# A change to a kernel

A Trainium2 kernel in raw Bass. Each change is traced through the code before it is run; then its result is given, and at the end why.

## The inputs

From the reference program:

~~~python
kernel_name = 'mk_decoder_preln_d1_seqx_r4_96f840'
~~~

The reference program's inputs, by name, type and shape:

~~~text
x: float32 [4, 512, 512]
itok_BxS_13_99985: int32 [4, 512]
ctx_2048: float32 [4, 512, 512]
L0_attn_Wr: float32 [512, 512]
L0_attn_br: float32 [512]
L0_attn_Wk: float32 [512, 512]
L0_attn_bk: float32 [512]
L0_attn_Wv: float32 [512, 512]
L0_attn_bv: float32 [512]
L0_attn_Wg: float32 [512, 512]
L0_attn_bg: float32 [512]
L0_attn_Wo: float32 [512, 512]
L0_attn_bo: float32 [512]
L0_attn_ln_g: float32 [512]
L0_attn_ln_b: float32 [512]
L0_attn_maa_k: float32 [512]
L0_attn_maa_v: float32 [512]
L0_attn_maa_r: float32 [512]
L0_attn_maa_g: float32 [512]
L0_attn_time_decay: float32 [32]
L0_attn_time_faaaa: float32 [32]
L0_ffn_w_fc: float32 [2048, 512]
L0_ffn_w_proj: float32 [512, 2048]
~~~

## The kernel

This version passes the check below. Parts that the changes do not touch are left out, as marked.

~~~python
import math
from contextlib import ExitStack
import numpy as np
import concourse.bass as bass
from concourse import mybir
F32 = mybir.dt.float32
F32R = mybir.dt.float32r
I32 = mybir.dt.int32
I8 = mybir.dt.int8
U32 = mybir.dt.uint32
ALU = mybir.AluOpType
ACT = mybir.ActivationFunctionType
X = mybir.AxisListType.X
ds = bass.ds
P = 128
B, T, C = 4, 512, 512
H, N = 32, 16
Q = 64
NCH = T // Q
G = C // P
TT = T // P
NT = B * TT
E = 4
# ... lines 24 to 32 left out
SHRINKS = np.linspace(0.4, 1.0, 16).astype(np.float32)[10:]
NS = len(SHRINKS)
# ... lines 35 to 40 stand in the diff
    pass
def bc(ap, *shape):
    return ap.to_broadcast([P, *shape])
def allocate(nc, ctx):
    k = Shared()
    def sb(name, shape, dt=F32):
        return ctx.enter_context(nc.sbuf_tensor(name, [P, *shape], dt))
# ... lines 48 to 57 left out
    k.W = [ctx.enter_context(nc.psum_tensor(f"work{i}", [P, 512], F32)) for i in range(4)]
    k.A = [ctx.enter_context(nc.psum_tensor(f"scores{i}", [P, 512], F32)) for i in range(4)]
    def dram(name, shape, dt=F32):
        return nc.dram_tensor(name, shape, dt).ap()
    k.rkvg = dram("rkvg", [4, B, G, P, T])
# ... lines 63 to 65 left out
    k.fc_deq = dram("fc_deq", [HID, C])
    k.proj_deq = dram("proj_deq", [C, HID])
    return k
def allocate_time_mix(nc, ctx, k):
    def sb(name, shape, dt=F32):
        return ctx.enter_context(nc.sbuf_tensor(name, [P, *shape], dt))
    k.wb = sb("wb", [G, Q])
    k.wkv = sb("wkv", [H, N])
# ... lines 74 to 79 stand in the diff
    def __init__(self, nc, ctx):
        def sem(kind):
            return ctx.enter_context(nc.semaphore("q_" + kind))
        self.w_loaded0, self.w_loaded1, self.stored, self.consts = sem("w_loaded0"), sem("w_loaded1"), sem("stored"), sem("consts")
        self.base_step, self.scaled, self.a_ready, self.t_ready = sem("base_step"), sem("scaled"), sem("a_ready"), sem("t_ready")
        self.d_ready, self.sq_ready, self.err_ready = sem("d_ready"), sem("sq_ready"), sem("err_ready")
# ... lines 86 to 98 stand in the diff
        self.d = [sb(f"d{i}", [qb, BLK]) for i in range(2)]
        if y_of is None:
            self.y = sb("y", [qb, BLK])
        self.err, self.cand = sb("err", [NS, qb]), sb("cand", [NS, qb])
        self.base = [sb(f"base{i}", [qb]) for i in range(2)]
        self.rbase = [sb(f"rbase{i}", [qb]) for i in range(2)]
        self.amax, self.least, self.pick = sb("amax", [qb]), sb("least", [qb]), sb("pick", [qb])
        self.scale, self.rscale = sb("scale", [qb]), sb("rscale", [qb])
    def signals(self, s):
        self.w_loaded0, self.w_loaded1, self.stored, self.consts = s.w_loaded0, s.w_loaded1, s.stored, s.consts
# ... lines 109 to 113 left out
    def magnitudes(self, j):
# ... lines 115 to 128 left out
    def store(self, sp, dst, n):
        sp.wait_ge(self.deq_ready, n + 1 + self.DEQ)
        sp.dma_start(dst, self.out(n).rearrange("p b e -> p (b e)")).then_inc(self.stored, 16)
# ... lines 132 to 169 left out
    def round_clip(self, dve, n):
        v = self.nc.vector
        dve.wait_ge(self.y_ready, n + 1 + self.Y)
        v.tensor_scalar(self.out(n), self.out(n), float(QMAX), -float(QMAX), ALU.min, ALU.max).then_inc(self.rounded, 1)
        dve.wait_ge(self.rounded, 2 * n + 1)
        v.tensor_scalar(self.out(n), self.out(n), MAGIC, MAGIC, ALU.add, ALU.subtract).then_inc(self.rounded, 1)
# ... lines 176 to 192 left out
    def to_base(self, pool, n, j):
# ... lines 194 to 196 left out
        self.nc.gpsimd.tensor_tensor(self.magnitudes(j), self.w[j][:], bc(self.rbase[j][:].unsqueeze(2), self.blocks, BLK), ALU.mult).then_inc(self.scaled, 1)
    def to_grid(self, pool, n, j):
        pool.wait_ge(self.pick_step, 6 * n + 6 + self.PICK)
        if self.y_of is None:
            pool.wait_ge(self.stored, 16 * n + self.STORED)
        self.nc.gpsimd.tensor_tensor(self.out(n), self.w[j][:], bc(self.rscale[:].unsqueeze(2), self.blocks, BLK), ALU.mult).then_inc(self.y_ready, 1)
    def from_grid(self, pool, n):
        pool.wait_ge(self.rounded, 2 * n + 2)
        self.nc.gpsimd.tensor_tensor(self.out(n), self.out(n), bc(self.scale[:].unsqueeze(2), self.blocks, BLK), ALU.mult).then_inc(self.deq_ready, 1)
PROJ_NEXT = [("q_base", 2), ("ln",), ("tr",), ("xt",), ("xx",), ("mix", 4), ("mix", 5), ("q_mag", 2)]
PROJ_FIRST = [("ln",), ("tr",), ("xt",), ("xx",), ("weights",), ("mix", 4), ("mix", 5), ("q_base", 2), ("q_mag", 2)]
PROJ_STEPS = [
    ("proj", 0), ("q_shrink", 0, 0), ("mix", 2), ("q_shrink", 0, 1), ("evac", 0, 0), ("q_shrink", 0, 2), ("proj", 1), ("mix", 3),
    ("evac", 0, 1), ("q_shrink", 0, 3), ("ln",), ("evac", 1, 0), ("q_shrink", 0, 4),
    ("evac", 1, 1), ("q_shrink", 0, 5), ("tr",), ("proj", 2), ("xt",), ("q_base", 1), ("q_pick", 0), ("q_grid", 0),
    ("q_mag", 1), ("xx",), ("mix", 4), ("q_round", 0), ("q_shrink", 1, 0), ("evac", 2, 0), ("q_deq", 0), ("proj", 3),
    ("q_shrink", 1, 1), ("evac", 2, 1), ("q_shrink", 1, 2), ("mix", 5), ("evac", 3, 0), ("q_shrink", 1, 3),
# ... lines 214 to 229 stand in the diff
        head_of, lam_of = sb("head_of", [8]), sb("lam_of", [G, 8])
        tok = sb("tok", [P], I32, p=NT)
# ... lines 232 to 234 left out
        onehot, prefix, slot_e = sb("onehot", [E, NT]), sb("prefix", [E, NT]), sb("slot_e", [E, NT])
        ones16 = sb("ones16", [NT])
        counts = sb("counts", [2, E])
# ... lines 238 to 273 stand in the diff
                sp.wait_ge(xT_filled, 4 * b + 4)
                sp.dma_start(xt[:], x_v[ds(b, 1)].rearrange("o p t c -> p (o t) c")).then_inc(x_loaded, 16)
            def load_w(i):
                sp.dma_start(w_nat[i][:], weights[i].rearrange("(g p) i -> p g i", p=P)).then_inc(w_in[i], 16)
            def load_tile(b, j):
                q.load(sp, w_v[ds(2 * b + j, 1)].rearrange("o p x -> p (o x)"), 2 * b + j, j)
            def zero_rows(b):
                sp.dma_start(sorted_v[ds(b, 1)].rearrange("o p t d -> p (o t) d"),
                             zeros[:].unsqueeze(1).to_broadcast([P, SLOT_TILES // B, C])).then_inc(zeroed, 16)
            def store(b, m):
# ... lines 284 to 290 stand in the diff
                store(b, 0)
                store(b, 1)
                if more:
                    load_tile(b + 1, 0)
# ... lines 295 to 304 stand in the diff
                load_w(i)
            load_tile(0, 0)
# ... lines 307 to 309 left out
            sp.wait_ge(zeros_ready, 1)
# ... lines 311 to 319 stand in the diff
        def _(pool):
# ... lines 321 to 355 left out
            g.memset(xT[:, :, 0:1], 0.0).then_inc(xT_zero, 1)
# ... lines 357 to 364 stand in the diff
                        q.to_base(pool, 2 * b + arg[0], arg[0] % 2)
                    elif step == "q_grid":
                        q.to_grid(pool, 2 * b + arg[0], arg[0])
                    elif step == "q_deq":
# ... lines 369 to 374 left out
        def _(act):
            s = nc.scalar
            def weight_copies(lo, hi):
                for u in range(lo, hi):
                    w, ic = divmod(u, G)
                    dst = wo if w == 4 else wt[w]
                    act.wait_ge(wt_filled, u + 1)
                    s.activation(dst[:, ic, :], k.W[u % 4][:], ACT.Copy).then_inc(wt_done, 1)
            def steps(b, script):
                for step, *arg in script:
# ... lines 385 to 388 left out
                    elif step == "ln":
                        act.wait_ge(stat_step, 9 * b + 9 + 9)
                        s.activation(std[:], mv[:, :, 1], ACT.Sqrt, bias=k.eps[:, 0:1]).then_inc(std_ready, 1)
                    elif step == "xt":
                        for ic in range(G):
                            act.wait_ge(xT_filled, 4 * b + 4 + ic + 1 + 4)
                            act.wait_ge(mixed, 16 * b + 16 + 16)
# ... lines 396 to 407 stand in the diff
            act.dma_start(lam_all[:], a["time_decay"].partition_broadcast(P)).then_inc(heads_in, 16)
            act.dma_start(u_all[:], a["time_faaaa"].partition_broadcast(P)).then_inc(heads_in, 16)
            act.sem_inc(proj_filled, 16)
            act.sem_inc(proj_done, 8)
# ... lines 412 to 422 left out
                s.activation(k.wm[:, hp, :], dpos[:], ACT.Exp, scale=lam_pair[:, hp:hp + 1]).then_inc(tables, 1)
# ... lines 424 to 430 stand in the diff
            done = [0]
# ... lines 432 to 536 left out
        def _(pe):
            t = nc.tensor
            def weight_transposes(lo, hi):
                for u in range(lo, hi):
                    w, ic = divmod(u, G)
                    if ic == 0:
                        pe.wait_ge(w_in[w], 16)
                    if u >= 4:
                        pe.wait_ge(wt_done, u - 3)
                    for oc in range(G):
                        if w == 2:
                            m = t.matmul(k.W[u % 4][:, P * oc:P * oc + P], w_nat[w][:, oc, P * ic:P * ic + P],
                                         centre[:], start=True, stop=True)
                        else:
                            m = t.transpose(k.W[u % 4][:, P * oc:P * oc + P], w_nat[w][:, oc, P * ic:P * ic + P], k.ident[:])
                    m.then_inc(wt_filled, 1)
            def steps(b, script):
                for step, *arg in script:
                    if step == "tr":
                        pe.wait_ge(xn_ready, 4 * b + 4 + 4)
                        for ic in range(G):
                            if not (isinstance(b, int) and b < 0):
                                pe.wait_ge(proj_done, 16 * b + 4 + ic + 1 + 8)
                            for tt in range(TT):
                                m = t.transpose(k.A[ic][:, P * tt:P * tt + P], xt[:, tt, P * ic:P * ic + P], k.ident[:])
                            m.then_inc(xT_filled, 1)
                    elif step == "weights":
# ... lines 564 to 569 stand in the diff
                        banks = (k.W, k.A)[m % 2]
                        for oc in range(G):
                            pe.wait_ge(proj_done, 16 * b + 4 * m - 8 + oc + 1 + 8)
                            if m == 3 and not (isinstance(b, int) and b == B - 1):
                                pe.wait_ge(xT_ready, 4 * b + 4 + oc + 1)
# ... lines 575 to 577 left out
                            mm.then_inc(proj_filled, 1)
            pe.sem_inc(xT_filled, 4)
            pe.wait_ge(const_step, N_CONST)
            pe.wait_ge(eid_ready, 1)
            t.transpose(k.W[2][:, 0:NT], eid_row[:], k.ident[0:NT, 0:NT]).then_inc(small_mm, 1)
            pe.wait_ge(vecs_in, 16 * 10)
            t.transpose(k.W[3][:, 0:10 * G], vecs[:], k.ident[0:10 * G, 0:10 * G]).then_inc(small_mm, 1)
            pe.wait_ge(tot_ready, 1)
            t.matmul(k.W[1][:, 0:E], tri[:], tiles[:], start=True, stop=True).then_inc(small_mm, 1)
            t.matmul(k.W[1][:, E:2 * E], ones[:], tiles[:], start=True, stop=True).then_inc(small_mm, 1)
            pe.wait_ge(cols_ready, 1)
            t.matmul(k.W[0][:, 0:G], centre[:], k.cols[:, BV, :], start=True, stop=True).then_inc(small_mm, 1)
            steps(-1, PROJ_FIRST)
            pe.wait_ge(wt_done, WO)
# ... lines 592 to 600 stand in the diff
        ahead = word.endswith("+")
        name = word.rstrip("+")
        kind = name.rstrip("0123456789_")
# ... lines 604 to 614 stand in the diff
    sqr1_1 ysq2 kbd1+ vbd1+ pos1_3 sqr1_2 ysq3 turn0 grstd2 turn1 pos1_4 turn2 grstd3 turn3 mag0+ sqr1_3 turn4 sqr1_4 pos1_5
    vn0+ kbd2+ sqr1_5 pos0_0+ pos0_1+ uT0+ sqr0_0+ vn1+ pos0_2+ sqr0_1+ kbd3+ pos0_3+ vbd2+ pos0_4+ rstd turn5 turn6 turn7
# ... lines 617 to 623 stand in the diff
    err0_5+ zn0+ gated0+ sums0_4+ kn3+ sums0_5+ attm3_0+ pick0+
""")
PE_ORDER = order("""
    sc3 vT3 var1 u3 y2 kT0+ y3 turn0 var2 sc0+ var3 turn1 turn2 turn3 turn4 vT0+ sc1+ wo0 u0+ vT1+ wo1 wo2 kT1+ wo3 turn5
# ... lines 628 to 638 stand in the diff
            return ctx.enter_context(nc.semaphore("at_" + name))
        rkv, gate = two("u_rkv", [3, T]), two("u_gate", [T])
        rw = two("rw", [T])
        def part(zone, i, n):
            return zone[:, n * i:n * i + n]
        rm = [part(zone_hi, i, 4 * T).rearrange("p (j c t) -> p j c t", j=4, c=NCH) for i in range(2)]
        attm = [part(zone_hi, 2 + i, 4 * T).rearrange("p (c j t) -> p c j t", c=NCH, j=4) for i in range(2)]
        kbd = [part(zone_lo, i, 2 * T).rearrange("p (c a t) -> p c a t", c=NCH, a=2) for i in range(2)]
# ... lines 647 to 659 stand in the diff
        kn_filled, kn_ready, vn_filled, vn_ready = sem("kn_filled"), sem("kn_ready"), sem("vn_filled"), sem("vn_ready")
        u_filled, u_ready, scanned = sem("u_filled"), sem("u_ready"), sem("scanned")
        y_filled, yc_ready, sq_ready, var_filled, gvar_ln, grstd = sem("y_filled"), sem("yc_ready"), sem("sq_ready"), sem("var_filled"), sem("gvar_ln"), sem("grstd")
        zn_ready, gated = sem("zn_ready"), sem("gated")
        wo_filled, x_loaded, xb_ready, x1_ready, x1_stored = sem("wo_filled"), sem("x_loaded"), sem("xb_ready"), sem("x1_ready"), sem("x1_stored")
        stat_step, var_ln, rstd_ready, h_ready, slots_now = sem("stat_step"), sem("var_ln"), sem("rstd_ready"), sem("h_ready"), sem("slots_now")
        turned, at_hi_ready, at_lo_ready = sem("turned"), sem("at_hi_ready"), sem("at_lo_ready")
        rows_left = sem("rows_left")
        x_v = a["x"].rearrange("b (t p) c -> b p t c", p=P)
        x1_v = k.x1.rearrange("(b t p) c -> b p t c", b=B, p=P)
# ... lines 670 to 676 stand in the diff
        def at_place(t, u):
# ... lines 678 to 682 left out
        def bank_of(kind, g, x=0):
            return k.W[ring[(kind, g, x)] % 4]
        def program(eng, script, step):
            for kind, i, ahead in script:
                if ahead:
                    step(-1, 0, kind, i)
            with eng.Fori(0, B - 1) as b:
                for kind, i, ahead in script:
                    step(b, b + 1 if ahead else b, kind, i)
# ... lines 692 to 722 stand in the diff
                    done(sp, x1_stored, 16 * b)
                    sp.sem_inc(passed, 1)
                    sp.dma_start(xb[:], x_v[ds(b, 1)].rearrange("o p t c -> p (o t) c")).then_inc(x_loaded, 16)
                elif kind == "st_x":
                    done(sp, x1_ready, 4 * b + 4)
# ... lines 728 to 734 stand in the diff
                sp.dma_start(raw(4 * i, 4), fc_v[i]).then_inc(fc_in[i], 16)
            done(sp, x1_stored, 16 * B)
            sp.wait_ge(q.stored, 16 * 4 * B + q.STORED)
        @block.gpsimd
        def _(pool):
            g_ = nc.gpsimd
            def step(body, b, kind, i):
                g = i[0] if i else 0
                U, p = 4 * b + g, g % 2
                n = N0 + 2 * b + g
                if kind == "rw":
                    pool.wait_ge(loaded[p], 48 * (2 * b + g // 2 + 1))
                    done(pool, y_filled, U - 1)
                    g_.tensor_tensor(rw[p][:].rearrange("p (c t) -> p c t", t=Q), rkv[p][:, 0, :].rearrange("p (c t) -> p c t", t=Q),
                                     bc(k.wb[:, g:g + 1, :], NCH, Q), ALU.mult).then_inc(rw_ready, 1)
                elif kind == "tobase":
                    q.to_base(pool, n, i[0])
                elif kind == "grid":
                    q.to_grid(pool, n, i[0])
                elif kind == "deq":
                    q.from_grid(pool, n)
                elif kind == "xbias":
                    pool.wait_ge(x_loaded, 16 * b + 16)
                    g_.tensor_tensor(xb[:], xb[:], k.bo[:].unsqueeze(1).to_broadcast([P, TT, C]), ALU.add).then_inc(xb_ready, 1)
                elif kind == "scat":
                    g_.tensor_copy(slot_now[:], k.slot[:, ds(4 * b, 4)]).then_inc(slots_now, 1)
                    pool.wait_ge(slots_now, 5 * b + 1)
                    for t in range(TT):
                        done(pool, h_ready, 4 * b + t + 1)
                        if t:
                            pool.wait_ge(slots_now, 5 * b + t + 1)
# ... lines 766 to 771 stand in the diff
            pool.sem_inc(rows_left, EARLIER)
            pool.sem_inc(rw_ready, EARLIER)
            program(pool, POOL_ORDER, step)
        @block.scalar
        def _(act):
            s = nc.scalar
            for x in (kbd_ready, vbd_ready, vn_ready, u_ready, yc_ready, sq_ready, gvar_ln, grstd):
                act.sem_inc(x, EARLIER)
            s.preload_act_table_set("natural_log_exp_and_others")
            def step(body, b, kind, i):
# ... lines 782 to 784 left out
                if kind == "turn":
                    if last(body):
# ... lines 787 to 789 left out
                        s.activation(at_place(at_hi, u), four(k.A[u % 4]), ACT.Copy).then_inc(at_hi_ready, 1)
# ... lines 791 to 820 left out
                elif kind == "ysq":
                    done(act, y_filled, U + 1)
                    done(act, gated, U - 1)
                    s.activation(yc[p][:], bank_of("y", g)[:], ACT.Copy).then_inc(yc_ready, 1)
                    done(act, var_filled, U)
                    s.activation(sq[:], bank_of("y", g)[:], ACT.Square).then_inc(sq_ready, 1)
                elif kind == "grstd":
                    done(act, var_filled, U + 1)
                    done(act, zn_ready, U)
                    s.activation(grstd_t[:], bank_of("var", g)[:], ACT.Ln, bias=k.eps[:, 1:2]).then_inc(gvar_ln, 1)
                    done(act, gvar_ln, U + 1)
                    s.activation(grstd_t[:], grstd_t[:], ACT.Exp, scale=-0.5).then_inc(grstd, 1)
                elif kind == "rstd":
                    act.wait_ge(stat_step, 9 * b + 9)
                    s.activation(ln_var[:], mv[:, :, 1], ACT.Ln, bias=k.eps[:, 0:1]).then_inc(var_ln, 1)
                    act.wait_ge(var_ln, b + 1)
                    done(act, h_ready, 4 * b)
                    s.activation(rstd[:], ln_var[:], ACT.Exp, scale=-0.5).then_inc(rstd_ready, 1)
            program(act, ACT_ORDER, step)
# ... lines 840 to 847 stand in the diff
                g = i[0] if i else 0
                U, p = 4 * b + g, g % 2
                n = N0 + 2 * b + g
                if kind == "turn":
                    if last(body):
                        u = i[0]
# ... lines 854 to 859 stand in the diff
                    q.difference(dve, n, g, i[1])
# ... lines 861 to 901 left out
                    v.tensor_tensor(xb[:, t, :], bank_of("wo", 0, t)[:], xb[:, t, :], ALU.add).then_inc(x1_ready, 1)
# ... lines 903 to 917 left out
        def _(pe):
# ... lines 919 to 925 left out
            def bank(body, kind, g, x=0):
                at = ring[(kind, g, x)]
# ... lines 928 to 940 left out
            def step(body, b, kind, i):
# ... lines 942 to 991 left out
                elif kind == "var":
                    w = bank(body, "var", g)
                    done(pe, sq_ready, U + 1)
                    t_.matmul(w[:], k.j16[:], sq[:], start=True, stop=True).then_inc(var_filled, 1)
                elif kind == "turn":
                    if last(body):
                        u = i[0]
                        pe.wait_ge(raw_in, 16 * E)
# ... lines 1000 to 1006 left out
                elif kind == "wo":
                    t = i[0]
                    done(pe, gated, 4 * b + 4)
                    w = bank(body, "wo", 0, t)
                    tok = slice(P * t, P * t + P)
# ... lines 1012 to 1017 stand in the diff
    for kind, i, ahead in PE_ORDER:
        if kind in ("kT", "vT"):
            uses += [({"kT": "kn", "vT": "vn"}[kind], i[0], x, ahead) for x in range(2)]
        elif kind in ("u", "y", "var"):
            uses.append((kind, i[0], 0, ahead))
        elif kind == "wo":
            uses.append((kind, 0, i[0], ahead))
    assert len(uses) % 4 == 0
    return uses
# ... lines 1027 to 1033 stand in the diff
""")
SEARCH_ACT = order("""
    gap mag pos0 gap pos1 gap sqr0 pos2 gap sqr1 pos3 gap sqr2 pos4 gap sqr3 pos5 gap sqr4 gap sqr5
""")
def search_steps(script, gap):
    out = []
    for n in reversed(range(B)):
        at = SEARCH_PERIOD * n
        for kind, i, _ in script:
# ... lines 1043 to 1047 left out
def experts(nc, k, at_hi, at_lo, fc_hi, fc_lo, raw, raw_t, w_proj, signals, fc_in, pj_in, scattered):
    ctx = ExitStack()
    with ctx:
        def two(name, shape, dt=F32):
            return [ctx.enter_context(nc.sbuf_tensor(f"{name}{i}", [P, *shape], dt)) for i in range(2)]
        def sem(name):
            return ctx.enter_context(nc.semaphore("ex_" + name))
        N0 = 4 * B
        hn, gu, yo = two("ex_h", [C]), two("ex_gu", [C]), two("ex_y", [C])
        hh, hl, gh, gl = two("ex_hT_hi", [4, P], F32R), two("ex_hT_lo", [4, P], F32R), two("ex_guT_hi", [4, P], F32R), two("ex_guT_lo", [4, P], F32R)
        loaded, stored = [sem(f"loaded{i}") for i in range(2)], [sem(f"stored{i}") for i in range(2)]
        fc_filled, fc_hi_ready, fc_lo_ready = sem("fc_filled"), sem("fc_hi_ready"), sem("fc_lo_ready")
# ... lines 1060 to 1066 stand in the diff
        early_banks = [k.A[3], k.A[2], k.A[1], k.A[0], k.W[3], k.W[2]]
        h_v = k.h_sorted.rearrange("(t p) d -> t p d", p=P)
# ... lines 1069 to 1077 left out
        block = ctx.enter_context(nc.Block())
        @block.sync
        def _(sp):
# ... lines 1081 to 1084 left out
            sp.wait_ge(scattered, 64 * B)
# ... lines 1086 to 1109 left out
        def _(pool):
# ... lines 1111 to 1118 left out
        def _(pe):
# ... lines 1120 to 1172 left out
        def _(act):
# ... lines 1174 to 1185 left out
            def search(gap):
# ... lines 1187 to 1218 left out
        def _(dve):
# ... lines 1220 to 1228 left out
            def search(gap):
# ... lines 1230 to 1257 left out
FT = FB // P
NBLK = B * T // FB
LAG = 2
def ffn(nc, k, out, fc_hi, fc_lo, pj_hi, pj_lo, raw_t, raw_at, pj_in):
    ctx = ExitStack()
    with ctx:
        def sb(name, shape, dt=F32):
            return ctx.enter_context(nc.sbuf_tensor("ff_" + name, [P, *shape], dt))
        def sem(name):
            return ctx.enter_context(nc.semaphore("ff_" + name))
        xs = [sb(f"x{i}", [FT, C]) for i in range(2)]
        yg = sb("y", [FT, C])
        place = [raw_at]
        def late(name, shape, dt=F32):
            at = place[0]
# ... lines 1273 to 1278 left out
        stats, mv, std, rstd, pause = sb("stats", [FT, 6]), sb("mv", [FT, 2]), sb("std", [FT]), sb("rstd", [FT]), sb("pause", [1])
        x_in, x_out, y_in = [sem(f"x_in{i}") for i in range(2)], [sem(f"x_out{i}") for i in range(2)], sem("y_in")
# ... lines 1281 to 1294 left out
        block = ctx.enter_context(nc.Block())
        @block.sync
        def _(sp):
# ... lines 1298 to 1309 left out
        def _(pool):
# ... lines 1311 to 1318 left out
        def _(act):
# ... lines 1320 to 1354 left out
        def _(dve):
# ... lines 1356 to 1419 left out
        def _(pe):
# ... lines 1421 to 1428 left out
            def proj(g):
# ... lines 1430 to 1481 left out
def decoder_block(nc, a, out):
    with ExitStack() as ctx:
        k = allocate(nc, ctx)
# ... lines 1485 to 1508 stand in the diff
                experts(nc, k, at_hi, at_lo, fc_hi, fc_lo, raw, raw_t, a["w_proj"], signals, fc_in, pj_in, scattered)
            pj_hi, pj_lo = (part.enter_context(nc.sbuf_tensor(n, [P, HC, C], F32R)) for n in ("pj_hi", "pj_lo"))
            ffn(nc, k, out, fc_hi, fc_lo, pj_hi, pj_lo, raw_t, raw_at, pj_in)
_NAMES = {"x": "x", "tok": "itok_BxS_13_99985", "ctx": "ctx_2048", "w_fc": "L0_ffn_w_fc", "w_proj": "L0_ffn_w_proj"}
# ... lines 1513 to 1528 left out
~~~

## The check

Each version is built for the chip and then run in the instruction-level simulator with its race detector on. The run must end, and the outputs must be finite and agree with the reference within bounds. A version can fail by a data race, a semaphore race, a deadlock, NaN or inf, wrong values, a read of memory that it has not written, or a refusal by the build. The simulator fills memory that was never written with NaN and refuses most reads of bytes that still belong to an earlier tile.

## Change 1, to the kernel above

~~~diff
--- before.py
+++ after.py
@@ -35,6 +35,7 @@
 QW = 1024
 ROW_AT = 640
 ROW_EX = HID - 2 * ROW_AT
+RAW_BYTES = 16 * 512 * 4
 TINY = 1e-8
 BIG_LAM = 1e30
 class Shared:
@@ -74,6 +75,14 @@
     k.wm = sb("wm", [H // 2, Q])
     k.scan_w = sb("scan_w", [G, 32, NCH - 1])
     k.bo = sb("bo_rows", [C])
+class Area:
+    def __init__(self, nc, at, size):
+        self.nc, self.at, self.end = nc, at, at + size
+    def place(self, name, shape, dt=F32, p=P):
+        t = self.nc.alloc_sbuf_tensor_at(name, [p, *shape], dt, offset=self.at)
+        self.at += -(-math.prod(shape) * (1 if dt == I8 else 4) // 32) * 32
+        assert self.at <= self.end, name
+        return t
 VEC_NAMES = ["br", "bk", "bv", "bg", "ln_g", "ln_b", "maa_r", "maa_k", "maa_v", "maa_g"]
 BR, BK, BV, BG, LNG, LNB, MAA = 0, 1, 2, 3, 4, 5, 6
 class QuantSignals:
@@ -86,13 +95,13 @@
         self.pick_step, self.y_ready, self.rounded, self.deq_ready = sem("pick_step"), sem("y_ready"), sem("rounded"), sem("deq_ready")
 class Quant:
     D, ERR, Y, DEQ, PICK, STORED = 2, 2, 2, 1, 12, 16
-    def __init__(self, nc, ctx, k, signals, name, width, magnitudes=2, y_of=None):
+    def __init__(self, nc, place, k, signals, name, width, magnitudes=2, y_of=None):
         self.signals(signals)
         self.nc, self.shrink, self.top, self.off = nc, k.shrink, k.top, k.off
         self.blocks = qb = width // BLK
         self.y_of = y_of
         def sb(kind, shape, dt=F32):
-            return ctx.enter_context(nc.sbuf_tensor(f"{name}_{kind}", [P, *shape], dt))
+            return place(f"{name}_{kind}", shape, dt)
         self.w = [sb(f"w{i}", [qb, BLK]) for i in range(2)]
         self.a = [sb(f"a{i}", [qb, BLK]) for i in range(magnitudes)]
         self.t = [sb(f"t{i}", [qb, BLK], I8) for i in range(2)]
@@ -214,16 +223,33 @@
     ("evac", 3, 1), ("q_shrink", 1, 4), ("q_base", 2), ("q_shrink", 1, 5), ("q_mag", 2), ("q_pick", 1),
     ("q_grid", 1), ("q_round", 1), ("q_deq", 1),
 ]
-PROJ_LAST = [x for x in PROJ_STEPS if x not in PROJ_NEXT]
-def front(nc, k, q, a, wt, wo):
-    ctx = ExitStack()
-    with ctx:
-        def sb(name, shape, dt=F32, p=P):
-            return ctx.enter_context(nc.sbuf_tensor(name, [p, *shape], dt))
+PROJ_LAST = [x for x in PROJ_STEPS if x not in PROJ_NEXT and x not in (("q_round", 1), ("q_deq", 1))]
+PROJ_LAST.insert(PROJ_LAST.index(("evac", 1, 1)) + 1, ("wo",))
+LAST_TILE = 2 * B - 1
+WT_BYTES, X_BYTES, SETUP_BYTES, KEEP_BYTES = 4 * G * C * 4, 24608, 22016, 10752
+TM_BYTES = WT_BYTES + X_BYTES + SETUP_BYTES + KEEP_BYTES
+def front(nc, ctx, block, k, q, a, wo, zone_at, tm_at, first_loads, proj_done, mixed, out_stored, blank, wt_done):
+    if True:
         def sem(name):
             return ctx.enter_context(nc.semaphore(name))
+        zone = Area(nc, zone_at, 2 * RAW_BYTES)
+        projected = Area(nc, tm_at, WT_BYTES)
+        rows = Area(nc, tm_at + WT_BYTES, X_BYTES)
+        setup = Area(nc, tm_at + WT_BYTES + X_BYTES, SETUP_BYTES)
+        keep = Area(nc, tm_at + WT_BYTES + X_BYTES + SETUP_BYTES, KEEP_BYTES)
+        sb = setup.place
         weights = [a["Wr"], a["Wk"], a["Wv"], a["Wg"], a["Wo"]]
-        w_nat = [sb(f"w_nat{i}", [G, C]) for i in range(5)]
+        wt = [projected.place(f"wt{m}", [G, C]) for m in range(4)]
+        w_nat, xm = [None] * 5, [None] * 4
+        for i in (2, 3):
+            w_nat[i] = zone.place(f"w_nat{i}", [G, C])
+        for i in (2, 3):
+            xm[i] = zone.place(f"xm{i}", [G, T])
+        for i in (0, 1):
+            w_nat[i] = zone.place(f"w_nat{i}", [G, C])
+        for i in (0, 1):
+            xm[i] = zone.place(f"xm{i}", [G, T])
+        w_nat[4] = sb("w_nat4", [G, C])
         vecs = sb("vecs", [P], p=10 * G)
         lam_all, u_all = sb("lam_all", [H]), sb("u_all", [H])
         lam_ch, lam_pair, u_pair = sb("lam_ch", [G]), sb("lam_pair", [H // 2]), sb("u_pair", [H // 2])
@@ -238,36 +264,31 @@
         over, tiles = sb("over", [E, NT]), sb("tiles", [E])
         first, off = sb("first", [E]), sb("off", [E])
         slot_f, exp_c, exp_f = sb("slot_f", [NT]), sb("exp_c", [SLOT_TILES, E - 1]), sb("exp_f", [SLOT_TILES])
-        centre, tri, ones, zeros = sb("centre", [P]), sb("tri", [P]), sb("ones", [P]), sb("zeros", [C])
+        centre, tri, ones, zeros = sb("centre", [P]), sb("tri", [P]), sb("ones", [P]), keep.place("zeros", [C])
         t_row, diff, rev = sb("t_row", [Q]), sb("diff", [Q]), sb("rev", [1])
         k128, tile_no = sb("k128", [NT]), sb("tile_no", [SLOT_TILES])
         dpos, dgt, deq0 = sb("dpos", [Q]), sb("dgt", [Q]), sb("deq0", [Q])
         not_first = sb("not_first", [32, NCH - 1])
         w_q, wkv_h, diag_u = sb("w_q", [G]), sb("wkv_h", [H]), sb("diag_u", [H // 2, Q])
-        xt = sb("x_in", [TT, C])
-        stats, mv, std, rstd = sb("stats", [TT, 6]), sb("mv", [TT, 2]), sb("std", [TT]), sb("rstd", [TT])
-        pause = sb("pause", [1])
-        xT = sb("xT", [G, T + 1])
-        xx = sb("xx", [G, T])
-        xm = [sb(f"xm{i}", [G, T]) for i in range(4)]
-        out = [sb(f"proj_out{i}", [T]) for i in range(2)]
+        xt, xT, xx = rows.place("x_in", [TT, C]), rows.place("xT", [G, T + 1]), rows.place("xx", [G, T])
+        out = [keep.place(f"proj_out{i}", [T]) for i in range(G)]
+        stats, mv, std, rstd = (keep.place(n, s) for n, s in (("stats", [TT, 6]), ("mv", [TT, 2]), ("std", [TT]), ("rstd", [TT])))
+        pause = keep.place("pause", [1])
         vecs_in, heads_in, routed_in, bo_in = sem("vecs_in"), sem("heads_in"), sem("routed_in"), sem("bo_in")
         w_in = [sem(f"w_in{i}") for i in range(5)]
         zeros_ready, zeroed, const_step, dve_step = sem("zeros_ready"), sem("zeroed"), sem("const_step"), sem("dve_step")
-        wt_filled, wt_done = sem("wt_filled"), sem("wt_done")
+        wt_filled = sem("wt_filled")
         small_mm, lam_exp, tables, lam_ready, eid_ready = sem("small_mm"), sem("lam_exp"), sem("tables"), sem("lam_ready"), sem("eid_ready")
         cols_ready, tot_ready, small_read = sem("cols_ready"), sem("tot_ready"), sem("small_read")
         x_loaded, stat_step, std_ready, rstd_ready, xn_ready = sem("x_loaded"), sem("stat_step"), sem("std_ready"), sem("rstd_ready"), sem("xn_ready")
         xT_filled, xT_ready, xx_ready, xT_zero = sem("xT_filled"), sem("xT_ready"), sem("xx_ready"), sem("xT_zero")
-        mixed, proj_filled, proj_done = sem("mixed"), sem("proj_filled"), sem("proj_done")
-        out_stored = [sem(f"out_stored{i}") for i in range(2)]
+        proj_filled = sem("proj_filled")
         x_v = a["x"].rearrange("b (t p) c -> b p t c", p=P)
         w_v = a["w_fc"].rearrange("(n p r) i -> n p (r i)", p=P, r=2)
         deq_v = k.fc_deq.rearrange("(n p r) i -> n p (r i)", p=P, r=2)
         sorted_v = k.h_sorted.rearrange("(n t p) d -> n p t d", n=B, p=P)
         N_CONST = 21
         WO = 4 * G
-        block = ctx.enter_context(nc.Block())
         @block.sync
         def _(sp):
             def load_x(b):
@@ -284,7 +305,7 @@
                 for oc in range(G):
                     sp.wait_ge(proj_done, 16 * b + 4 * m + oc + 1 + 8)
                     dst = k.rkvg[m, ds(b, 1), oc].rearrange("o p t -> p (o t)")
-                    sp.dma_start(dst, out[oc % 2][:]).then_inc(out_stored[oc % 2], 16)
+                    sp.dma_start(dst, out[oc][:]).then_inc(out_stored[oc], 16)
             def batch(b, more):
                 if more:
                     load_x(b + 1)
@@ -295,10 +316,12 @@
                 store(b, 2)
                 zero_rows(b)
                 q.store(sp, deq_v[ds(2 * b, 1)].rearrange("o p x -> p (o x)"), 2 * b)
+                if not more:
+                    first_loads(sp)
                 store(b, 3)
                 if more:
                     load_tile(b + 1, 1)
-                q.store(sp, deq_v[ds(2 * b + 1, 1)].rearrange("o p x -> p (o x)"), 2 * b + 1)
+                    q.store(sp, deq_v[ds(2 * b + 1, 1)].rearrange("o p x -> p (o x)"), 2 * b + 1)
             sp.dma_start(tok[:], a["tok"].rearrange("b (i p) -> (b i) p", p=P)).then_inc(routed_in, 16)
             load_x(0)
             for i in range(4):
@@ -311,9 +334,8 @@
             with sp.Fori(0, B - 1) as b:
                 batch(b, True)
             batch(B - 1, False)
-            for i in range(2):
-                sp.wait_ge(out_stored[i], 16 * (8 * B + 1))
-            sp.wait_ge(q.stored, 16 * 2 * B + q.STORED)
+            for i in range(G):
+                sp.wait_ge(out_stored[i], 16 * (4 * B + 1))
             sp.wait_ge(bo_in, 16)
             sp.wait_ge(zeroed, 16 * B)
         @block.gpsimd
@@ -357,8 +379,11 @@
             q.constants(pool)
             q.init(pool)
             g.memset(zeros[:], 0.0).then_inc(zeros_ready, 1)
+            for i in range(G):
+                pool.sem_inc(out_stored[i], 16)
+            pool.wait_ge(wt_done, WO)
             for i in range(2):
-                pool.sem_inc(out_stored[i], 16)
+                g.memset(w_nat[i][:], 0.0).then_inc(blank, 1)
             def steps(b, script):
                 for step, *arg in script:
                     if step == "q_base":
@@ -396,12 +421,14 @@
                             s.activation(xT[:, ic, 1:T + 1], k.A[ic][:], ACT.Copy).then_inc(xT_ready, 1)
                     elif step == "weights":
                         weight_copies(0, WO)
+                    elif step == "wo":
+                        weight_copies(WO, 5 * G)
                     elif step == "evac":
                         m, half = arg
                         for oc in (2 * half, 2 * half + 1):
                             act.wait_ge(proj_filled, 16 * b + 4 * m + oc + 1 + 16)
-                            act.wait_ge(out_stored[oc % 2], 16 * (8 * b + 2 * m + oc // 2 + 1))
-                            s.activation(out[oc % 2][:], (k.W, k.A)[m % 2][oc][:], ACT.Silu if m == 3 else ACT.Identity,
+                            act.wait_ge(out_stored[oc], 16 * (4 * b + m + 1))
+                            s.activation(out[oc][:], (k.W, k.A)[m % 2][oc][:], ACT.Silu if m == 3 else ACT.Identity,
                                          bias=k.bv_c[:, oc:oc + 1] if m == 2 else k.cols[:, m, oc:oc + 1]).then_inc(proj_done, 1)
             for i, name in enumerate(VEC_NAMES):
                 act.dma_start(vecs[G * i:G * i + G, :], a[name].rearrange("(g p) -> g p", p=P)).then_inc(vecs_in, 16)
@@ -424,7 +451,6 @@
             with act.Fori(0, B - 1) as b:
                 steps(b, PROJ_STEPS)
             steps(B - 1, PROJ_LAST)
-            weight_copies(WO, 5 * G)
         @block.vector
         def _(dve):
             v = nc.vector
@@ -564,6 +590,11 @@
                         pe.wait_ge(cols_ready, 1)
                         pe.wait_ge(small_read, 1)
                         weight_transposes(0, WO)
+                    elif step == "wo":
+                        for i in range(G):
+                            pe.wait_ge(proj_done, 16 * b + i + 1 + 8)
+                        weight_transposes(WO, 5 * G)
+                        pe.wait_ge(wt_done, 5 * G)
                     elif step == "proj":
                         m = arg[0]
                         pe.wait_ge(mixed, 16 * b + 4 * m + 4 + 16)
@@ -592,9 +623,6 @@
             with pe.Fori(0, B - 1) as b:
                 steps(b, PROJ_STEPS)
             steps(B - 1, PROJ_LAST)
-            for i in range(G):
-                pe.wait_ge(proj_done, 16 * (B - 1) + 8 + i + 1 + 8)
-            weight_transposes(WO, 5 * G)
 def order(text):
     steps = []
     for word in text.split():
@@ -604,11 +632,11 @@
         steps.append((kind, [int(x) for x in name[len(kind):].split("_") if x], int(ahead)))
     return steps
 SP_ORDER = order("""
-    ld_rm3 ld_rkv0+ ld_x ld_rkv1+ ld_c ld_rm0+ ld_g2 ld_t0+ ld_g3 ld_rm1+ ld_rkv2+ st_t0 ld_g0+ ld_g1+ ld_rkv3+ ld_rm2+
+    ld_rm3 ld_rkv0+ ld_x ld_rkv1+ ld_c ld_rm0+ ld_g2 ld_t0+ tail+ ld_g3 ld_rm1+ ld_rkv2+ st_t0 ld_g0+ ld_g1+ ld_rkv3+ ld_rm2+
     ld_t1+ st_x st_t1
 """)
 POOL_ORDER = order("""
-    rw0+ tobase0+ rw1+ grid1 deq1 rw2+ tobase1+ scat left rw3+ xbias+ grid0+ deq0+
+    rw0+ tail+ tobase0+ rw1+ grid1 deq1 rw2+ tobase1+ scat left rw3+ xbias+ grid0+ deq0+
 """)
 ACT_ORDER = order("""
     uT1 pos0_5 sqr0_3 vn2 mag1 vbd3 uT2 kbd0+ grstd0 sqr0_4 vbd0+ pos1_0 sqr0_5 pos1_1 ysq1 vn3 uT3 grstd1 sqr1_0 pos1_2
@@ -617,7 +645,7 @@
     turn8 turn9 turn10 turn11 turn12 turn13 turn14 turn15 sqr0_2+ ysq0+
 """)
 DVE_ORDER = order("""
-    err1_0 attm3_1 scan3 err1_1 sums1_0 zn1 err1_2 round0 gated1 base0+ sums1_1 kn0+ sums1_2 attm0_0+ zn2 err1_3 attm0_1+
+    err1_0 attm3_1 scan3 err1_1 sums1_0 zn1 err1_2 round0 gated1 base0+ sums1_1 kn0+ tail+ sums1_2 attm0_0+ zn2 err1_3 attm0_1+
     gated2 zn3 gated3 turn0 err1_4 turn1 attm1_0+ sums1_3 turn2 sums1_4 turn3 err1_5 turn4 res0 sums1_5 err0_0+ err0_1+
     scan0+ pick1 sums0_0+ res1 res2 round1 kn1+ sums0_1+ res3 err0_2+ err0_3+ moments kn2+ base1+ sums0_2+ attm1_1+ h turn5
     turn6 turn7 turn8 turn9 turn10 turn11 turn12 turn13 turn14 turn15 attm2_0+ scan1+ attm2_1+ err0_4+ sums0_3+ scan2+
@@ -628,11 +656,16 @@
     turn6 turn7 turn8 turn9 turn10 turn11 turn12 turn13 turn14 turn15 kT2+ u1+ y0+ vT2+ sc2+ u2+ var0+ kT3+ y1+
 """)
 EARLIER = 64
-def attention(nc, k, q, a, wo, raw, raw_in, zone_hi, zone_lo, at_hi, at_lo, fc_in, scattered):
+def time_mix(nc, k, signals, a, wo, raw, raw_at, raw_in, zone_hi, zone_lo, zone_at, tm_at, at_hi, at_lo, fc_in, scattered):
     ctx = ExitStack()
     with ctx:
-        def sb(name, shape, dt=F32):
-            return ctx.enter_context(nc.sbuf_tensor(name, [P, *shape], dt))
+        late = Area(nc, tm_at, WT_BYTES)
+        search = Area(nc, tm_at + WT_BYTES, X_BYTES)
+        early = Area(nc, tm_at + WT_BYTES + X_BYTES, SETUP_BYTES)
+        small = Area(nc, tm_at + TM_BYTES - 288, 288)
+        q_front = Quant(nc, Area(nc, raw_at, RAW_BYTES).place, k, signals, "q", QW)
+        q = Quant(nc, search.place, k, signals, "p", ROW_AT)
+        sb = early.place
         def two(name, shape, dt=F32):
             return [sb(f"{name}{i}", shape, dt) for i in range(2)]
         def sem(name):
@@ -647,13 +680,12 @@
         vbd = [part(zone_lo, 2 + i, 2 * T).rearrange("p (c a t) -> p c a t", c=NCH, a=2) for i in range(2)]
         kn = [part(zone_lo, 4 + i, 2 * T).rearrange("p (c n) -> p c n", c=NCH) for i in range(2)]
         vn = [part(zone_lo, 6 + i, 2 * T).rearrange("p (c n) -> p c n", c=NCH) for i in range(2)]
-        uT, ssc = sb("uT", [32, NCH - 1]), two("ssc", [32, NCH - 1])
-        yc, sq, grstd_t = two("yc", [T]), sb("sq", [T]), sb("grstd_t", [T])
-        yg = sb("yg", [G, T])
-        xb, h = sb("xb", [TT, C]), sb("h_rows", [TT, C])
-        stats, mv, ln_var, rstd = sb("stats2", [TT, 6]), sb("mv2", [TT, 2]), sb("ln_var2", [TT]), sb("rstd2", [TT])
-        slot_now = sb("slot_now", [TT], U32)
-        pause, pause_p = sb("pause2", [1]), sb("pause_p", [1])
+        uT, *ssc = (search.place(n, [32, NCH - 1]) for n in ("uT", "ssc0", "ssc1"))
+        *yc, sq, grstd_t = (late.place(n, [T]) for n in ("yc0", "yc1", "sq", "grstd_t"))
+        yg, xb, h = (late.place(n, [TT, C]) for n in ("yg", "xb", "h_rows"))
+        stats, mv, ln_var, rstd = (small.place(n, s) for n, s in (("stats2", [TT, 6]), ("mv2", [TT, 2]), ("ln_var2", [TT]), ("rstd2", [TT])))
+        slot_now = small.place("slot_now", [TT], U32)
+        pause, pause_p = small.place("pause2", [1]), small.place("pause_p", [1])
         loaded, gate_in = [sem(f"loaded{i}") for i in range(2)], [sem(f"gate_in{i}") for i in range(2)]
         rm_loaded, blank, passed = [sem(f"rm_loaded{i}") for i in range(2)], sem("blank"), sem("passed")
         kbd_ready, vbd_ready, rw_ready, scores_filled, attm_ready = sem("kbd_ready"), sem("vbd_ready"), sem("rw_ready"), sem("scores_filled"), sem("attm_ready")
@@ -670,7 +702,10 @@
         w_v = a["w_proj"].rearrange("(i p) x -> i p x", p=P)
         deq_v = k.proj_deq.rearrange("(i p) x -> i p x", p=P)
         fc_v = k.fc_deq.rearrange("(i u p) d -> i p u d", u=4, p=P)
+        fc_rows = k.fc_deq.rearrange("(n p r) i -> n p (r i)", p=P, r=2)
         N0 = 2 * B
+        proj_done, mixed, wt_done = sem("proj_done"), sem("mixed"), sem("wt_done")
+        out_stored = [sem(f"out_stored{i}") for i in range(G)]
         block = ctx.enter_context(nc.Block())
         def last(body):
             return isinstance(body, int) and body == B - 1
@@ -692,31 +727,53 @@
             for kind, i, ahead in script:
                 if not ahead:
                     step(B - 1, B - 1, kind, i)
+        def load_unit(sp, b, g):
+            for m in (1, 2, 0):
+                sp.dma_start(rkv[g % 2][:, m, :], k.rkvg[m, ds(b, 1), g].rearrange("o p t -> p (o t)")).then_inc(loaded[g % 2], 16)
+        def load_blocks(sp, b, g):
+            for j in range(4):
+                sp.dma_start(rm[g % 2][32 * j:32 * j + 32, j].rearrange("p c t -> p (c t)"),
+                             k.rkvg[0, ds(b, 1), g, 32 * j:32 * j + 32].rearrange("o p t -> p (o t)")).then_inc(rm_loaded[g % 2], 16)
+        def load_gate(sp, b, g):
+            sp.dma_start(gate[g % 2][:], k.rkvg[3, ds(b, 1), g].rearrange("o p t -> p (o t)")).then_inc(gate_in[g % 2], 16)
+        def first_loads(sp):
+            for i in range(G):
+                sp.wait_ge(out_stored[i], 16 * (4 + 1))
+            load_unit(sp, 0, 0)
+            load_unit(sp, 0, 1)
+            sp.wait_ge(blank, 2)
+            for g in range(2):
+                load_blocks(sp, 0, g)
+                load_gate(sp, 0, g)
+        front(nc, ctx, block, k, q_front, a, wo, zone_at, tm_at, first_loads, proj_done, mixed, out_stored, blank, wt_done)
         @block.sync
         def _(sp):
-            def step(_, b, kind, i):
+            def step(body, b, kind, i):
                 g = i[0] if i else 0
                 U, p = 4 * b + g, g % 2
+                if isinstance(body, int) and body < 0 and kind in ("ld_rkv", "ld_rm", "ld_g") and g < 2:
+                    return
                 if kind == "ld_rkv":
                     done(sp, kbd_ready, 2 * U - 2)
                     done(sp, vbd_ready, 2 * U - 2)
                     sp.sem_inc(passed, 1)
                     done(sp, rw_ready, U - 1)
-                    for m in (1, 2, 0):
-                        sp.dma_start(rkv[p][:, m, :], k.rkvg[m, ds(b, 1), g].rearrange("o p t -> p (o t)")).then_inc(loaded[p], 16)
+                    load_unit(sp, b, g)
                 elif kind == "ld_rm":
                     done(sp, scores_filled, 4 * U - 4)
-                    for j in range(4):
-                        sp.dma_start(rm[p][32 * j:32 * j + 32, j].rearrange("p c t -> p (c t)"),
-                                     k.rkvg[0, ds(b, 1), g, 32 * j:32 * j + 32].rearrange("o p t -> p (o t)")).then_inc(rm_loaded[p], 16)
+                    load_blocks(sp, b, g)
                 elif kind == "ld_g":
                     done(sp, gated, U - 1)
-                    sp.dma_start(gate[p][:], k.rkvg[3, ds(b, 1), g].rearrange("o p t -> p (o t)")).then_inc(gate_in[p], 16)
+                    load_gate(sp, b, g)
                 elif kind == "ld_t":
                     q.load(sp, w_v[ds(b, 1), :, ROW_AT * g:ROW_AT * g + ROW_AT].rearrange("o p x -> p (o x)"), N0 + 2 * b + g, g)
+                elif kind == "tail":
+                    if isinstance(body, int) and body < 0:
+                        q_front.store(sp, fc_rows[LAST_TILE], LAST_TILE)
                 elif kind == "st_t":
                     q.store(sp, deq_v[ds(b, 1), :, ROW_AT * g:ROW_AT * g + ROW_AT].rearrange("o p x -> p (o x)"), N0 + 2 * b + g)
                 elif kind == "ld_c":
+                    sp.wait_ge(q.stored, 16 * N0 + q.STORED)
                     sp.dma_start(raw(4 * b, 4), a["ctx"][ds(b, 1)].rearrange("o (f p) d -> p (o f) d", p=P)).then_inc(raw_in, 16)
                 elif kind == "ld_x":
                     done(sp, h_ready, 4 * b)
@@ -728,7 +785,8 @@
                     sp.sem_inc(passed, 1)
                     sp.dma_start(x1_v[ds(b, 1)].rearrange("o p t c -> p (o t) c"), xb[:]).then_inc(x1_stored, 16)
             sp.sem_inc(x1_stored, EARLIER)
-            sp.wait_ge(blank, 2)
+            sp.wait_ge(mixed, 16 * B + 16)
+            sp.wait_ge(proj_done, 16 * B + 8)
             program(sp, SP_ORDER, step)
             for i in range(4):
                 sp.wait_ge(turned, 4 * i + 4)
@@ -766,6 +824,9 @@
                         g_.tensor_tensor(pause_p[:], k.eps[:, 0:1], k.eps[:, 0:1], ALU.mult).then_inc(slots_now, 1)
                         g_.indirect_dma_start(k.h_sorted[:, :], bass.IndirectOffsetOnAxis(slot_now[:, t:t + 1], 0),
                                               h[:, t, :], None).then_inc(scattered, 16)
+                elif kind == "tail":
+                    if isinstance(body, int) and body < 0:
+                        q_front.from_grid(pool, LAST_TILE)
                 elif kind == "left" and not last(body):
                     pool.wait_ge(scattered, 64 * b + 64)
                     pool.sem_inc(rows_left, 1)
@@ -840,8 +901,6 @@
         @block.vector
         def _(dve):
             v = nc.vector
-            for x in rm:
-                v.memset(x[:], 0.0).then_inc(blank, 1)
             for x in (kn_ready, attm_ready, scanned, zn_ready, gated, x1_ready, h_ready):
                 dve.sem_inc(x, EARLIER)
             def step(body, b, kind, i):
@@ -854,6 +913,9 @@
                         done(dve, y_filled, 4 * B)
                         dve.wait_ge(at_hi_ready, u + 1)
                         v.tensor_tensor(at_place(at_lo, u), four(k.A[u % 4]), at_place(at_hi, u).bitcast(F32), ALU.subtract).then_inc(at_lo_ready, 1)
+                elif kind == "tail":
+                    if isinstance(body, int) and body < 0:
+                        q_front.round_clip(dve, LAST_TILE)
                 elif kind == "base":
                     q.base_scale(dve, n, g, B + b + 1)
                 elif kind == "err":
@@ -1012,6 +1074,7 @@
                     for g in range(G):
                         m = t_.matmul(w[:], yg[:, g, tok], wo[:, g, :], start=(g == 0), stop=(g == G - 1))
                     m.then_inc(wo_filled, 1)
+            pe.wait_ge(proj_done, 16 * B + 8)
             program(pe, PE_ORDER, step)
 def work_bank_uses():
     uses = []
@@ -1027,7 +1090,6 @@
 bank_uses = work_bank_uses()
 ring = {u[:3]: i for i, u in enumerate(bank_uses)}
 USED_TILES = NT + E - 1
-RAW_BYTES = 16 * 512 * 4
 SEARCH_PERIOD = 8
 SEARCH_DVE = order("""
     base0 gap gap err0 gap err1 gap sums0 err2 gap sums1 err3 gap sums2 err4 gap sums3 err5 gap sums4 gap sums5 pick gap gap round
@@ -1060,7 +1122,9 @@
         hT_filled, hT_hi, hT_lo, p_filled, silu_ready, gu_ready = sem("hT_filled"), sem("hT_hi"), sem("hT_lo"), sem("p_filled"), sem("silu_ready"), sem("gu_ready")
         guT_filled, guT_hi, guT_lo, y_filled, y_ready = sem("guT_filled"), sem("guT_hi"), sem("guT_lo"), sem("y_filled"), sem("y_ready")
         hT_bank, p_bank, guT_bank, y_bank, fc_bank = k.W[0:2], k.W[2:4], k.A[0:2], k.A[2], k.A[3]
-        q = Quant(nc, ctx, k, signals, "e", ROW_EX, 1,
+        def sb(name, shape, dt=F32):
+            return ctx.enter_context(nc.sbuf_tensor(name, [P, *shape], dt))
+        q = Quant(nc, sb, k, signals, "e", ROW_EX, 1,
                   lambda n: raw_t[:, 4 * (n - N0):4 * (n - N0) + 4].rearrange("p u x -> p (u x)")[:, 2 * ROW_AT:].rearrange("p (b e) -> p b e", e=BLK))
         w_v = w_proj.rearrange("(i p) x -> i p x", p=P)
         EARLY = 6
@@ -1485,24 +1549,21 @@
         raw_in = ctx.enter_context(nc.semaphore("raw_in"))
         fc_in, pj_in = ([ctx.enter_context(nc.semaphore(f"{n}{i}")) for i in range(4)] for n in ("fc_in", "pj_in"))
         scattered = ctx.enter_context(nc.semaphore("scattered"))
+        raw_t = ctx.enter_context(nc.sbuf_tensor("raw", [P, 16, 512], F32, side="right"))
+        raw_at = nc.sbuf_top
+        zone = ExitStack()
+        zone_hi, zone_lo = (zone.enter_context(nc.sbuf_tensor(n, [P, 16 * 512], F32, side="right")) for n in ("zone_hi", "zone_lo"))
+        zone_at = nc.sbuf_top
+        at_hi, at_lo = (nc.alloc_sbuf_tensor_at(n, [P, 4 * E, 512], F32R, offset=raw_at - (i + 1) * RAW_BYTES)
+                        for i, n in enumerate(("at_hi", "at_lo")))
+        signals = QuantSignals(nc, ctx)
+        def raw(n, count):
+            return raw_t[:, n:n + count] if isinstance(n, int) else raw_t[:, ds(n, count)]
         with ExitStack() as part:
-            signals = QuantSignals(nc, ctx)
             allocate_time_mix(nc, part, k)
             wo = part.enter_context(nc.sbuf_tensor("wo", [P, G, C], F32))
-            with ExitStack() as proj:
-                q = Quant(nc, proj, k, signals, "q", QW)
-                wt = [proj.enter_context(nc.sbuf_tensor(f"wt{m}", [P, G, C], F32)) for m in range(4)]
-                front(nc, k, q, a, wt, wo)
-            raw_t = ctx.enter_context(nc.sbuf_tensor("raw", [P, 16, 512], F32, side="right"))
-            raw_at = nc.sbuf_top
-            zone = ExitStack()
-            zone_hi, zone_lo = (zone.enter_context(nc.sbuf_tensor(n, [P, 16 * 512], F32, side="right")) for n in ("zone_hi", "zone_lo"))
-            at_hi, at_lo = (nc.alloc_sbuf_tensor_at(n, [P, 4 * E, 512], F32R, offset=raw_at - (i + 1) * RAW_BYTES)
-                            for i, n in enumerate(("at_hi", "at_lo")))
-            def raw(n, count):
-                return raw_t[:, n:n + count] if isinstance(n, int) else raw_t[:, ds(n, count)]
-            q = Quant(nc, part, k, signals, "p", ROW_AT)
-            attention(nc, k, q, a, wo, raw, raw_in, zone_hi, zone_lo, at_hi, at_lo, fc_in, scattered)
+            part.enter_context(nc.sbuf_tensor("time_mix_area", [P, TM_BYTES // 4], F32, side="right"))
+            time_mix(nc, k, signals, a, wo, raw, raw_at, raw_in, zone_hi, zone_lo, zone_at, nc.sbuf_top, at_hi, at_lo, fc_in, scattered)
         with ExitStack() as part:
             fc_hi, fc_lo = (part.enter_context(nc.sbuf_tensor(n, [P, 4, HID], F32R)) for n in ("fc_hi", "fc_lo"))
             with zone:
~~~

### Trace

1. Hunks in order.
- `RAW_BYTES`, `Area.place` (fixed offsets), `Quant` takes `place`.
- `PROJ_LAST` drops `q_round 1` and `q_deq 1`, gains `("wo",)` after `("evac", 1, 1)`.
- `front`: `wt`, `w_nat`, `xm`, `xt/xT/xx`, `out` (now 4) go into areas; the block is shared with attention.
- SP: `out_stored[oc]`, `first_loads` in the last batch, last `q.store` moved to `tail`.
- Pool: memsets of `w_nat[0..1]` raise `blank`.
- ACT and PE: step `wo`, new `evac` waits.
- `time_mix`: areas `late`, `search`, `early` alias front buffers; `q_front` sits on `raw`.
- SP: waits on `mixed`, `proj_done`, `q.stored`; DVE memsets of `rm` removed; PE waits `proj_done`.
- `experts` passes `sb`; `decoder_block` allocates `raw` and the zones first.

2. Area sums, bytes per partition. `projected`: 4×8192 = 32768. `rows`: 8192 + 8224 (8208 rounded up) + 8192 = 24608, exactly `X_BYTES`. `keep`: 2048 + 8192 + 96 + 32×4 = 10464 = 10752 − 288, so `small` begins where `keep` ends. `small`: 96 + 32×6 = 288. `early`: 12288 + 4096 + 4096 = 20480 ≤ 22016. `late`: 8192 + 24576 = 32768. `zone`: 8×8192 = 65536. `setup`, `search` and `q_front` depend on constants left out. `TM_BYTES` = 90144; with `raw` and the zones 188448, with `wo` 196640; the rest of the total is not printed.

3. `out_stored`. Each starts at 16 and gains 16 per (b, m). `evac` for b=0, m=0 waits 16; b=1, m=2 waits 112, the six earlier stores plus the seed; b=3, m=3 waits 256. The final wait is 272 = 16 + 16×16. One store is in flight per semaphore, since the next needs the `evac` that waited for it. In `first_loads`, 80 means batch 0's four stores per buffer, the data that the loads of `rkvg[m, 0, g]` read.

4. Step `wo` and banks. PE waits `proj_done` up to 48+4+8 = 60, the evacuation of m=0 from `k.W`. `weight_transposes(16, 20)` waits `wt_done` ≥ 13..16, fills `W[0..3]`, then PE waits `wt_done` ≥ 20 before `proj 2` rewrites `k.W`. ACT reaches `wo` after `evac 1,1`, which of PE's steps needs none after `proj 1`, issued before PE's `wo`. No cycle forms.

5. Zone map. With `side="right"`, `zone_lo` is lower, as `at_lo` at `raw_at − 2·RAW_BYTES` indicates. `zone_lo` holds `w_nat2`, `w_nat3`, `xm2`, `xm3`; `zone_hi` holds `w_nat0`, `w_nat1`, `xm0`, `xm1`. `rm[i] = part(zone_hi, i, 2048)` covers `w_nat[i]`, `attm` covers `xm0/1`, `kbd` covers `w_nat2`, `vbd` covers `w_nat3`, `kn` covers `xm2`, `vn` covers `xm3`.

6. Zeroing of `rm`. Pool waits `wt_done` ≥ 16, so all transposes reading `w_nat[0..1]` are finished before the memset. SP waits `blank` ≥ 2 before `load_blocks`. The ordering holds. Who writes those bytes under the name `zone_hi`? Removed: `v.memset(x[:], 0.0)` for `x in rm`. Remaining: `load_blocks` writes `rm[p][32j:32j+32, j]`, only 32 of 128 partitions for each j. The other 96 partitions of each block were last written as `w_nat0` or `w_nat1`, by `g.memset(w_nat[i][:], 0.0)`, a different tensor placed on the same bytes. The zero fill exists because `rm` is a block-diagonal operand whose off-diagonal part is consumed. The score matmul itself is in lines left out. By the stated rule, most reads of bytes that still belong to an earlier tile are refused; three quarters of each `rm` is in that state from unit 0 to the end, with correct values but under the wrong name.

7. `first_loads` over `setup`. `early` puts `u_rkv0` at 0–6144, `u_rkv1` at 6144–12288, `u_gate` to 16384. `w_nat4` is at 0–8192 of the same area and is read by PE in step `wo` of batch 3. SP issues `first_loads` after `store(3, 2)`, whose waits reach `proj_done` ≥ 48+8+4+8 = 68. `evac 2` follows `proj 2`, which follows `pe.wait_ge(wt_done, 5 * G)`. The `w_nat4` reads are therefore complete. The other setup tiles are read before the batch loop on PE and ACT, ahead of that chain; the DVE setup lines are not printed. `rkv` and `gate` are written whole by DMA under their own names before use.

8. `kn`, `vn`, `attm` over `xm`. `xm3` is read by `proj 3` of batch 3. `vn0` and `kn0` are computed from banks that attention's PE fills, and PE first passes `proj_done` ≥ 72 = 8 + 64. `kbd0` on ACT is issued after its wait on `proj_filled` for `evac 3,1`, long after the `w_nat2` reads. These close.

9. `late` and `search`. `yc`, `sq`, `grstd_t` lie on `wt0`; `yg`, `xb`, `h` on `wt1..3`. `xb` is loaded by SP after `proj_done` ≥ 72, so the projections have ended. `q.w` lies on `xt` and is loaded by `ld_t0+` after `mixed` ≥ 80 and `proj_done` ≥ 72. `ysq0+` waits `y_filled`, downstream of PE's wait.

10. The tail, n = 7. Pool's `to_grid(7)` stays in `PROJ_LAST`. DVE `round_clip(7)` waits `y_ready` ≥ 10 and `rounded` ≥ 15. Pool `from_grid(7)` waits `rounded` ≥ 16; SP `store(7)` waits `deq_ready` ≥ 9. Can this cycle? Before its tail DVE runs `base0+` (needs `ld_t0+`, which precedes SP's tail) and `kn0+` (needs PE `kT0+`, fed by `first_loads`). Pool runs only `rw0+` first, waiting `loaded[0]` ≥ 48. The wait inside `q.load` for n=8 is left out, as are those of `base_scale`. On the printed waits every count is reachable.

11. Shared counters across two `Quant` objects. `round0` for n=8 lies in the loop body, after the tail. `grid0+` waits `stored` ≥ 16×8+16 = 144, which includes tile 7's store, and follows Pool's tail. `ld_c` waits the same 144 before `ctx` overwrites `raw`, where `q_front.y` lives. That store depends on `from_grid(7)`, the last user of `q_front.scale`.

12. Waits lost with the block boundary. `q.stored` at the end of front is replaced by step 11. `rkvg` of batch b ≥ 1 is covered by SP's `out_stored` ≥ 272. `h_sorted` zeroing is waited on by SP (`zeroed` ≥ 64); Pool's first `scat` follows `xbias+`, which waits `x_loaded` from a DMA SP issued after that wait. `wo` is complete at `wt_done` ≥ 20 on PE. `rw` at 16384–20480 of `setup` is written by Pool after `loaded[0]`, behind the chain of step 7.

13. Weighing. The semaphore counts, bank reuse and area sums that can be formed all close. Possible but unshown faults are a tight SBUF total (step 2) and a missing order on an aliased tile in unprinted lines. The one defect visible in printed lines is step 6: the off-diagonal zeros of `rm` are written only as `w_nat`, independent of schedule, and are met at the first scores matmul of batch 0. The forecast is a refused read of bytes that still belong to another tile.

Verdict before the run: it reads memory that it has not written, or goes out of bounds (chance of passing: 30 in 100).

### Result

The version read memory that it had not written, or went out of bounds.

~~~text
RuntimeError: Attempt to read data for sbuf tensor zone_hi (id: 19) accessed memory that's potentially conflicting with
  - w_nat0_123 (line 82, 
~~~

## Trying a fix

Step 6 found this: the refused read of `zone_hi` (id 19) meets `w_nat0_123`, placed through line 82; the message is cut there. The zero fill of both `rm` halves must be written under `zone_hi`, still behind `wt_done` and counted in `blank`.

~~~diff
--- before.py
+++ after.py
@@ -229,5 +229,5 @@
 WT_BYTES, X_BYTES, SETUP_BYTES, KEEP_BYTES = 4 * G * C * 4, 24608, 22016, 10752
 TM_BYTES = WT_BYTES + X_BYTES + SETUP_BYTES + KEEP_BYTES
-def front(nc, ctx, block, k, q, a, wo, zone_at, tm_at, first_loads, proj_done, mixed, out_stored, blank, wt_done):
+def front(nc, ctx, block, k, q, a, wo, zone_at, tm_at, first_loads, proj_done, mixed, out_stored, blank, wt_done, score_blocks):
     if True:
         def sem(name):
@@ -384,5 +384,5 @@
             pool.wait_ge(wt_done, WO)
             for i in range(2):
-                g.memset(w_nat[i][:], 0.0).then_inc(blank, 1)
+                g.memset(score_blocks[i][:], 0.0).then_inc(blank, 1)
             def steps(b, script):
                 for step, *arg in script:
@@ -746,5 +746,5 @@
                 load_blocks(sp, 0, g)
                 load_gate(sp, 0, g)
-        front(nc, ctx, block, k, q_front, a, wo, zone_at, tm_at, first_loads, proj_done, mixed, out_stored, blank, wt_done)
+        front(nc, ctx, block, k, q_front, a, wo, zone_at, tm_at, first_loads, proj_done, mixed, out_stored, blank, wt_done, rm)
         @block.sync
         def _(sp):
~~~

Each `rm[i]` covers the same 8192 bytes per partition as `w_nat[i]`, so the two memsets now hand all 128 partitions to `zone_hi`, after the transposes and before `load_blocks`. No count, engine or space total changes. The four-dimensional view was already accepted by the removed DVE memset. The remaining risk is a fault hidden behind this one, such as an unordered aliased tile in left-out lines or wrong values in the tail. Chance of passing: 80 in 100.

The patched version passed the check.

The run confirms that the zero fill written through `rm` satisfies the ownership rule and the check meets no later fault behind it; the patched version was not run on a chip. The patch quiets the check: both versions zero the same bytes, on the same engine, behind the same waits. It gives up no overlap and no part of the change.

## Why change 1 failed

The rule comes from the message and the check's statement: the simulator refuses most reads, under one tensor, of bytes last written under another tensor placed on them.

Before the change, the DVE loop `for x in rm` with `v.memset(x[:], 0.0)` wrote these bytes through `zone_hi` itself, so the zeros and the later loads carried one owner.

Change 1 zeroes them through `w_nat[0..1]`, and `load_blocks` then writes only its 32-partition blocks under `zone_hi`, so the other zeros still belong to `w_nat0` and `w_nat1` when they are read. The address arithmetic gives change 1 and its patched version the same zeros behind the same waits, so only the checker tells them apart (neither was run on a chip).

The trace in hindsight. Step 6 decided it, on the zone map of step 5, which had inferred from the offset of `at_lo` where `zone_hi` lies; the message confirms that overlap. That the reader is the scores matmul (steps 6 and 13) rested on left-out lines and remains likely, not shown. The patched version keeps the same areas and waits, so it settles the SBUF total of step 2 and, in the simulator, the unprinted DVE setup lines of step 7 and the unprinted waits of `q.load` and `base_scale` in step 10.

To carry over. When a change places tensors on shared SBUF bytes at fixed offsets and moves a zero fill or another write, check that the bytes are written through the tensor, or a view of it, under which they are later read, above all for an operand such as `rm` that later loads cover only in part.
